# A change to a kernel

A Trainium2 kernel in Tile. Each change is traced through the code before it is run; then its result is given, and at the end why.

## The inputs

The reference program's inputs, by name, type and shape:

~~~text
x: float32 [6250, 256]
src: int32 [100000]
dst: int32 [100000]
edge_attr_64: float32 [100000, 64]
L0_gnn_We: float32 [64, 256]
L0_gnn_be: float32 [256]
L0_gnn_W1: float32 [256, 256]
L0_gnn_b1: float32 [256]
L0_gnn_W2: float32 [256, 256]
L0_gnn_b2: float32 [256]
L0_gnn_gamma: float32 [256]
L0_gnn_beta: float32 [256]
L0_mix_ln1_w: float32 [256]
L0_mix_ln1_b: float32 [256]
L0_mix_Wx: float32 [256, 256]
L0_mix_bx: float32 [256]
L0_mix_Wq: float32 [32, 32]
L0_mix_Wk: float32 [32, 32]
L0_mix_Wv: float32 [32, 32]
L0_mix_Wo: float32 [256, 256]
L0_mix_bo: float32 [256]
L0_mix_ln2_w: float32 [256]
L0_mix_ln2_b: float32 [256]
L0_mix_W1: float32 [1024, 256]
L0_mix_b1: float32 [1024]
L0_mix_W2: float32 [256, 1024]
L0_mix_b2: float32 [256]
L0_ffn_W_gat: float32 [256, 16]
L0_ffn_att_src: float32 [4, 4]
L0_ffn_att_dst: float32 [4, 4]
L0_ffn_b_gat: float32 [16]
L0_ffn_ln_gamma: float32 [16]
L0_ffn_ln_beta: float32 [16]
L0_ffn_W1: float32 [4, 256, 512]
L0_ffn_b1: float32 [4, 512]
L0_ffn_W2: float32 [4, 512, 256]
L0_ffn_b2: float32 [4, 256]
L0_ffn_edge_index: int32 [2, 131072]
~~~

## The kernel

This version passes the check below. Parts that the changes do not touch are left out, as marked.

~~~python
from contextlib import ExitStack
import concourse.bass as bass
import concourse.tile as tile
from concourse import mybir
from concourse.masks import make_identity
from concourse._compat import with_exitstack
F32 = mybir.dt.float32
BF = mybir.dt.bfloat16
I32 = mybir.dt.int32
AF = mybir.ActivationFunctionType
OP = mybir.AluOpType
AX = mybir.AxisListType
PSUM = bass.MemoryType.PSUM
DRAM = bass.MemoryType.DRAM
P = 128
D = 256
KD = D // P
EDIM = 64
MH = 1024
MC = MH // P
NX = 4
XH = 512
XC = XH // P
NH = 4
NC16 = NH * NX
ROW = NC16 + NH
KHI = 64
KEYS = KHI * P
EPS = 1e-5
BIG = 1e30
GW = 4
EG = 8
HALF = EG // 2
AHEAD = 4
HG = 8
KEYBIT = 1 << 29
CW = 64
SURE = 12 * CW * P
@with_exitstack
def gps_layer_kernel(ctx: ExitStack, tc: tile.TileContext, a: dict, out: bass.AP):
    nc = tc.nc
    N = a["x"].shape[0]
    NQ = a["eaQ"].shape[0]
    NE = a["gat_dst"].shape[0]
    NT = (N + P - 1) // P
    NG = (NT + GW - 1) // GW
    NU = NQ * EG
    NUE = a["srcT"].shape[1]
    assert NUE % 2 == 0 and NU - EG < NUE <= NU
    CG = NE // P
    assert NE % P == 0 and NT <= KHI and N <= KEYS
    def rows(t):
        return min(P, N - t * P)
    def group(g):
        t0 = g * GW
        nt = min(GW, NT - t0)
        return t0, nt, min(GW * P, N - t0 * P)
    def parts(t0, nt):
        full = sum(rows(t0 + i) == P for i in range(nt))
        got = [(P, 0, full)] if full else []
        if full < nt:
            got.append((rows(t0 + full), full, 1))
        return got
    const = ctx.enter_context(tc.tile_pool(name="const", bufs=1))
    dram = ctx.enter_context(tc.tile_pool(name="scratch", bufs=1, space=DRAM))
    psum = ExitStack()
    general = [psum.enter_context(tc.tile_pool(name="psum", bufs=4, space=PSUM))]
    pmsg = psum.enter_context(tc.tile_pool(name="pmsg", bufs=2, space=PSUM))
    pwin = psum.enter_context(tc.tile_pool(name="pwin", bufs=2, space=PSUM))
    def bank(name):
        return general[0].tile([P, 512], F32, tag="bank", name=name)
    ident = const.tile([P, P], F32, name="ident")
    make_identity(nc, ident)
    jmp = const.tile([P, P], F32, name="jmp")
    nc.gpsimd.iota(jmp, pattern=[[1, P]], base=0, channel_multiplier=-1, allow_small_or_imprecise_dtypes=True)
    below = const.tile([P, P], F32, name="below")
    nc.vector.tensor_scalar(below, jmp, 0.0, None, op0=OP.is_lt)
    above = const.tile([P, P], F32, name="above")
    nc.vector.tensor_scalar(above, jmp, 0.0, None, op0=OP.is_gt)
    iotaf = const.tile([P, P], F32, name="iotaf")
    nc.gpsimd.iota(iotaf, pattern=[[1, P]], base=0, channel_multiplier=0, allow_small_or_imprecise_dtypes=True)
    iotah = const.tile([P, P], F32, name="iotah")
# ... lines 83 to 86 left out
    pcol = const.tile([P, 1], F32, name="pcol")
    nc.gpsimd.iota(pcol, pattern=[[1, 1]], base=0, channel_multiplier=1, allow_small_or_imprecise_dtypes=True)
    ones = const.tile([P, P], F32, name="ones")
    nc.vector.memset(ones, 1.0)
    eps = const.tile([P, 1], F32, name="eps")
    nc.vector.memset(eps, EPS)
    blocks = const.tile([P, P], F32, name="blocks")
# ... lines 94 to 96 left out
    def load(name, shape, pool=const, eng=None):
        t = pool.tile(shape, a[name].dtype, name="w_" + name)
        src = a[name]
        if len(shape) == 3 and len(src.shape) == 2:
            src = src.rearrange("(k p) n -> p k n", p=P)
        (eng or nc.sync).dma_start(t, src)
        return t
    def load_row(name, n, r=P):
        t = const.tile([r, n], F32, name="r_" + name)
        src = a[name]
        nc.sync.dma_start(t, bass.AP(tensor=src.tensor, offset=src.offset, ap=[[0, r], [1, n]]))
        return t
    def load(name, shape, pool=const, eng=None):
        t = pool.tile(shape, a[name].dtype, name="w_" + name)
        src = a[name]
        if len(shape) == 3 and len(src.shape) == 2:
            src = src.rearrange("(k p) n -> p k n", p=P)
        (eng or nc.scalar).dma_start(t, src)
        return t
    def load_row(name, n, pool=const, col0=0):
        t = pool.tile([P, n], F32, name="r_" + name)
        src = a[name]
        nc.scalar.dma_start(t, bass.AP(tensor=src.tensor, offset=src.offset, ap=[[0, P], [1, n]]))
        return t
    tab_all = const.tile([P, NT, ROW], F32, name="tab_all")
    adst_all = const.tile([P, NT, 8], F32, name="adst_all")
    gate = const.tile([P, NT, NX], F32, name="gate")
    has = const.tile([P, KHI], F32, name="has")
    start_i = const.tile([P, KHI], I32, name="start_i")
    end_i = const.tile([P, KHI], I32, name="end_i")
    live = const.tile([P, 1], I32, name="live")
    hif = const.tile([P, CG], BF, name="hif")
    lof = const.tile([P, CG], BF, name="lof")
    xn_d = dram.tile([N, D], F32, name="xn_d")
    xb_d = dram.tile([N, D], F32, name="xb_d")
    xmT_d = dram.tile([NG, P, KD, GW * P], F32, name="xmT_d")
    x1_d = dram.tile([N, D], F32, name="x1_d")
    xlT_d = dram.tile([NG, P, KD, GW * P], F32, name="xlT_d")
    tab_d = dram.tile([N, ROW], F32, name="tab_d")
    late_d = dram.tile([N + P, D], F32, name="late_d")
    st_d = dram.tile([NE + P, 8], F32, name="st_d")
    srt_d = dram.tile([NE], I32, name="srt_d")
    sum_d = dram.tile([NE, ROW + NH], F32, name="sum_d")
    y_d = dram.tile([NG, P, NX, GW, D], F32, name="y_d")
    def layernorm(pool, src, dst, t0, nt):
        st = pool.tile([P, GW, 6], F32, tag="ln_st", name="ln_st")
        mv = pool.tile([P, GW, 2], F32, tag="ln_mv", name="ln_mv")
        rs = pool.tile([P, GW], F32, tag="ln_rs", name="ln_rs")
# ... lines 145 to 153 left out
    def transpose_group(src, t0, nt, evict):
        for k in range(KD):
            ps = bank("tr")
            for i in range(nt):
                r = rows(t0 + i)
                nc.tensor.transpose(ps[:, i * P:i * P + r], src[:r, i, k * P:(k + 1) * P], ident[:r, :r])
            evict(k, ps)
    def node_rows(ap, t0, r, f, n):
        b = (t0 + f) * P
        return ap[b:b + (n - 1) * P + r, :].rearrange("(t p) d -> p t d", p=r)
    def load_nodes(pool, tag, ap, t0, nt, bufs=None):
        t = pool.tile([P, GW, D], F32, tag=tag, name=tag, bufs=bufs)
        for r, f, n in parts(t0, nt):
            nc.sync.dma_start(t[:r, f:f + n, :], node_rows(ap, t0, r, f, n))
        return t
    res = ctx.enter_context(ExitStack())
    eb = res.enter_context(tc.tile_pool(name="edge_b", bufs=1))
    with tc.tile_pool(name="pa", bufs=4) as pa:
        be = load_row("be", D, eb)
        for g in range(NG):
            t0, nt, cols = group(g)
            xt = load_nodes(pa, "xt", a["x"], t0, nt)
            xn = pa.tile([P, GW, D], F32, tag="xn", name="xn")
# ... lines 177 to 182 left out
    WIN = P // 2
    srcI = eb.tile([P, NUE], I32, name="srcI")
    nc.scalar.dma_start(srcI, a["srcT"])
    we = eb.tile([P, D], F32, name="we")
    for h in range(2):
        nc.scalar.dma_start(we[h * EDIM:(h + 1) * EDIM, :], a["We"])
    rel = eb.tile([P, NU], F32, name="rel")
    early = ExitStack()
    ep = early.enter_context(tc.tile_pool(name="edge_p", bufs=1))
    dstI = ep.tile([P, NUE], I32, name="dstI")
    nc.scalar.dma_start(dstI, a["dstT"])
    base = ep.tile([P, NU], F32, name="base")
    nc.gpsimd.iota(base, pattern=[[WIN, NQ], [0, EG]], base=-WIN, channel_multiplier=0,
                   allow_small_or_imprecise_dtypes=True)
    dstF = ep.tile([P, NU], F32, name="dstF")
# ... lines 198 to 200 left out
    late = ep.tile([P, NU], F32, name="late")
# ... lines 202 to 206 left out
    anyp = ep.tile([P, 1], F32, name="anyp")
    nc.vector.tensor_reduce(anyp, late, AX.X, OP.add)
    with tc.tile_pool(name="zero", bufs=1) as zp:
        ZW = 2048
        zf = zp.tile([P, ZW], F32, name="zf")
# ... lines 212 to 217 left out
    def tile_ok(u):
        return HALF <= u < NUE
    def edge_half(ea, i):
        s, h, j = i // 4, i // 2 % 2, i % 2
        c = (2 * s + j) * P
        return ea[h * EDIM:(h + 1) * EDIM, c:c + P], we[h * EDIM:(h + 1) * EDIM, :]
    def gather_src(xg, u):
        nc.gpsimd.indirect_dma_start(
            out=xg, out_offset=None, in_=xb_d[:, :],
            in_offset=bass.IndirectOffsetOnAxis(ap=srcI[:, u:u + 1], axis=0))
    pa_ = bank("any")
    nc.tensor.matmul(pa_[0:1, 0:1], anyp, ones[:, 0:1], start=True, stop=True)
    anyi = ep.tile([1, 1], I32, name="anyi")
    nc.vector.tensor_copy(anyi, pa_[0:1, 0:1])
    n_late = nc.values_load(anyi[0:1, 0:1], min_val=0, max_val=NU * P)
    with tc.If(n_late > 0):
        with tc.tile_pool(name="late", bufs=2) as lp:
            todump = lp.tile([P, NU], F32, name="todump", bufs=1)
            nc.vector.tensor_scalar(todump, dstF, -1.0, float(N), op0=OP.mult, op1=OP.add)
            nc.vector.tensor_scalar(todump, todump, pcol, None, op0=OP.add)
            for q in range(NQ):
                ea = lp.tile([P, HALF * P], F32, tag="ea", name="ea")
                nc.sync.dma_start(ea, a["eaQ"][q])
                for i in range(EG):
# ... lines 242 to 244 left out
                    xg = lp.tile([P, D], F32, tag="xg", name="xg")
# ... lines 246 to 249 left out
                    m = lp.tile([P, D], F32, tag="m", name="m")
# ... lines 251 to 254 left out
                    S = lp.tile([P, P], F32, tag="S", name="S")
                    nc.vector.tensor_scalar(S, pt[:, :P], dstF[:, u:u + 1], None, op0=OP.is_equal)
                    B = lp.tile([P, P], F32, tag="B", name="B")
                    nc.vector.tensor_tensor(B, S, below, OP.mult)
                    cnt = lp.tile([P, 1], F32, tag="cnt", name="cnt")
# ... lines 260 to 263 left out
                    idx = lp.tile([P, 1], I32, tag="idx", name="idx")
# ... lines 265 to 267 left out
                    ag = lp.tile([P, D], F32, tag="ag", name="ag")
# ... lines 269 to 275 left out
    resid = res.enter_context(tc.tile_pool(name="resid", bufs=1))
# ... lines 277 to 280 left out
    bdq = resid.tile([P, P], F32, name="bdq")
    bdkv = resid.tile([P, 2, P], F32, name="bdkv")
# ... lines 283 to 311 left out
    wmid = resid.tile([P, KD, D], F32, name="wmid")
    kmx = resid.tile([P, KD, NG], F32, name="kmx")
    kmax = resid.tile([P, KD], F32, name="kmax")
    kmr = resid.tile([P, KD, P], F32, name="kmr")
    kva = resid.tile([P, KD, P + 1], F32, name="kva")
    rk = res.enter_context(tc.tile_pool(name="rank_b", bufs=1))
    assert CG == 1024 and NE == P * CG and N <= KEYS == 1 << 13
    keys = [rk.tile([P, CG], F32, name=f"key{i}") for i in range(2)]
    with tc.tile_pool(name="split", bufs=1) as sp:
        si = sp.tile([P, CG], I32, name="si")
        nc.scalar.dma_start(si, a["gat_src"].rearrange("(p c) -> p c", p=P))
        nc.vector.tensor_scalar(si, si, float(N - 1), None, op0=OP.min)
        di = sp.tile([P, CG], I32, name="di")
        nc.scalar.dma_start(di, a["gat_dst"].rearrange("(p c) -> p c", p=P))
        nc.vector.tensor_scalar(di, di, float(KEYS - 1), None, op0=OP.min)
        ti = sp.tile([P, CG], I32, name="ti")
# ... lines 328 to 333 left out
    pi = rk.tile([P, 1], I32, name="pi")
    nc.vector.tensor_copy(pi, pcol)
    bits = rk.tile([P, 7], F32, name="bits")
    for j in range(7):
        bi = rk.tile([P, 1], I32, name=f"bi{j}")
        nc.vector.tensor_scalar(bi, pi, j, 1, op0=OP.logical_shift_right, op1=OP.bitwise_and)
        nc.vector.tensor_copy(bits[:, j:j + 1], bi)
    sg = rk.tile([P, 7], F32, name="sg")
    nc.vector.tensor_scalar(sg, bits, -2.0, 1.0, op0=OP.mult, op1=OP.add)
    nsg = rk.tile([P, 1], F32, name="nsg")
    nc.vector.tensor_scalar(nsg, sg[:, 0:1], -1.0, None, op0=OP.mult)
    turn = rk.tile([P, 7], F32, name="turn")
    nc.vector.tensor_tensor(turn[:, 1:], sg[:, 1:], sg[:, :6], OP.mult)
    def sort():
        cur, oth = keys
        def stage(x, y, d):
            xv = x.rearrange("p (b t d) -> p b t d", t=2, d=d)
            yv = y.rearrange("p (b t d) -> p b t d", t=2, d=d)
            nc.vector.tensor_tensor(yv[:, :, 0, :], xv[:, :, 0, :], xv[:, :, 1, :], OP.min)
            nc.vector.tensor_tensor(yv[:, :, 1, :], xv[:, :, 0, :], xv[:, :, 1, :], OP.max)
        def swap(x, y):
            for h in range(2):
                ps = bank("srt")
                for b in range(4):
                    c = (4 * h + b) * P
                    nc.tensor.transpose(ps[:, b * P:(b + 1) * P], x[:, c:c + P], ident)
                nc.scalar.activation(y[:, h * 512:(h + 1) * 512], ps[:, :512], AF.Copy)
        for k in range(1, 18):
# ... lines 362 to 377 left out
            if j >= 10:
                swap(cur, oth)
                cur, oth = oth, cur
                yield
                while j >= 10:
                    stage(cur, oth, 1 << (j - 10))
                    cur, oth = oth, cur
                    j -= 1
                    yield
                swap(cur, oth)
                cur, oth = oth, cur
                yield
            while j >= 0:
                stage(cur, oth, 1 << j)
                cur, oth = oth, cur
                j -= 1
                yield
        keys[:] = [cur, oth]
    pd = res.enter_context(tc.tile_pool(name="pd", bufs=2))
    zs, hms = {}, {}
    def first_mix(g):
        t0, nt, cols = group(g)
        xn = load_nodes(pd, "xn", xn_d, t0, nt)
        y = pd.tile([P, GW, D], F32, tag="y", name="y")
        layernorm(pd, xn, y, t0, nt)
        yT = pd.tile([P, KD, GW * P], F32, tag="chT", name="yT", bufs=4)
        transpose_group(y, t0, nt, lambda k, ps: nc.vector.tensor_scalar(
            yT[:, k, :cols], ps[:, :cols], ln1w[:, k:k + 1], ln1b[:, k:k + 1], op0=OP.mult, op1=OP.add))
        yield 2 * nt
        xm = pd.tile([P, KD, GW * P], F32, tag="xm", name="xm", bufs=2)
        for o in range(KD):
            ps = bank("xmid")
            for k in range(KD):
                nc.tensor.matmul(ps[:, :cols], wx[:, k, o * P:(o + 1) * P], yT[:, k, :cols],
                                 start=k == 0, stop=k == KD - 1)
            nc.scalar.activation(xm[:, o, :cols], ps[:, :cols], AF.Identity, bias=bx[:, o:o + 1])
            pk = bank("kT")
            nc.tensor.matmul(pk[:, :cols], bdkv[:, 0, :], xm[:, o, :cols], start=True, stop=True)
            nc.vector.tensor_reduce(kmx[:, o, g:g + 1], pk[:, :cols], AX.X, OP.max)
            yield 3 * nt
        nc.sync.dma_start(xmT_d[g, :, :, :cols], xm[:, :, :cols])
    def load_xm(g, cols):
        xm = pd.tile([P, KD, GW * P], F32, tag="xm", name="xm", bufs=2)
        nc.sync.dma_start(xm[:, :, :cols], xmT_d[g, :, :, :cols])
        return xm
    def k_rows():
        nc.vector.tensor_reduce(kmax, kmx, AX.X, OP.max)
        pr = bank("kmr")
        for o in range(KD):
            nc.tensor.matmul(pr[:, o * P:(o + 1) * P], kmax[:, o:o + 1].to_broadcast([P, P]), ident,
                             start=True, stop=True)
        nc.vector.tensor_copy(kmr, pr[:, :KD * P].rearrange("p (k c) -> p k c", k=KD))
        yield 2
    def second_mix(g):
        t0, nt, cols = group(g)
        xm = load_xm(g, cols)
        ek = pd.tile([P, GW, D], F32, tag="y", name="ek").rearrange("p t (k c) -> p t k c", k=KD)
        va = pd.tile([P, GW, KD, P + 1], F32, tag="va", name="va", bufs=1)
        nc.vector.memset(va[:, :, :, P:P + 1], 1.0)
        for i in range(nt):
            r = rows(t0 + i)
            ps = bank("kvin")
            for o in range(KD):
                nc.tensor.matmul(ps[:r, o * D:(o + 1) * D], xm[:, o, i * P:i * P + r],
                                 bdkv.rearrange("p t c -> p (t c)"), start=True, stop=True)
            pv = ps.rearrange("p (k t c) -> p k t c", k=KD, t=2)
            nc.vector.tensor_sub(ek[:r, i], pv[:r, :, 0, :], kmr[:r])
            nc.scalar.activation(ek[:r, i], ek[:r, i], AF.Exp)
            nc.scalar.activation(va[:r, i, :, :P], pv[:r, :, 1, :], AF.Copy)
            yield 4
        kv = bank("kv")
        for o in range(KD):
            c = slice(o * (P + 1), (o + 1) * (P + 1))
# ... lines 451 to 456 left out
        else:
            nc.vector.tensor_add(kva, kva, kvv)
        yield 2 * nt
    def mid_weights():
        for o in range(KD):
            rd = pd.tile([P, 1], F32, tag="rd", name="rd")
            nc.vector.reciprocal(rd, kva[:, o, P:P + 1])
            kn = pd.tile([P, P], F32, tag="kn", name="kn")
            nc.vector.scalar_tensor_tensor(kn, kva[:, o, :P], rd, blocks, op0=OP.mult, op1=OP.mult)
            pt = bank("kvT")
            nc.tensor.transpose(pt[:, :P], kn, ident)
            knT = pd.tile([P, P], F32, tag="knT", name="knT")
            nc.vector.tensor_copy(knT, pt[:, :P])
            pw = bank("wmid")
            nc.tensor.matmul(pw[:, :D], knT, wo[:, o, :], start=True, stop=True)
            nc.vector.tensor_add(wmid[:, o, :], pw[:, :D], bo8)
        yield 6
    def third_mix(g):
        t0, nt, cols = group(g)
        xm = load_xm(g, cols)
        xn = load_nodes(pd, "xn", xn_d, t0, nt)
        hm = pd.tile([P, GW, D], F32, tag="hm", name="hm")
        hms[g] = hm, xn
        for i in range(nt):
            r, m0 = rows(t0 + i), i * P
            ps = bank("q")
            for o in range(KD):
                nc.tensor.matmul(ps[:r, o * P:(o + 1) * P], xm[:, o, m0:m0 + r], bdq, start=True, stop=True)
            pv = ps[:, :D].rearrange("p (h s) -> p h s", h=8)
            mx = pd.tile([P, 8], F32, tag="qmx", name="qmx")
            nc.vector.tensor_reduce(mx[:r], pv[:r], AX.X, OP.max)
            q = pd.tile([P, 8, 32], F32, tag="q", name="q", bufs=3)
            nc.vector.tensor_tensor(q[:r], pv[:r], mx[:r].unsqueeze(2).to_broadcast([r, 8, 32]), OP.subtract)
            nc.scalar.activation(q[:r], q[:r], AF.Exp)
            sm = pd.tile([P, 8], F32, tag="qsm", name="qsm")
            nc.vector.tensor_reduce(sm[:r], q[:r], AX.X, OP.add)
            nc.vector.reciprocal(sm[:r], sm[:r])
            nc.vector.tensor_tensor(q[:r], q[:r], sm[:r].unsqueeze(2).to_broadcast([r, 8, 32]), OP.mult)
            qf = q.rearrange("p h s -> p (h s)")
            pt = bank("qT")
            for o in range(KD):
                nc.tensor.transpose(pt[:, o * P:o * P + r], qf[:r, o * P:(o + 1) * P], ident[:r, :r])
            qT = pd.tile([P, KD, P], F32, tag="qT", name="qT", bufs=3)
            nc.scalar.activation(qT[:, :, :r], pt[:, :KD * P].rearrange("p (k c) -> p k c", k=KD)[:, :, :r], AF.Copy)
            yield 4
            pa_ = bank("attn")
            for o in range(KD):
                nc.tensor.matmul(pa_[:r, :D], qT[:, o, :r], wmid[:, o, :], start=o == 0, stop=o == KD - 1)
            nc.vector.tensor_add(hm[:r, i, :], pa_[:r, :D], xn[:r, i, :])
            yield 4
        y = pd.tile([P, GW, D], F32, tag="y", name="y")
        layernorm(pd, hm, y, t0, nt)
        yT = pd.tile([P, KD, GW * P], F32, tag="chT", name="yT", bufs=4)
        transpose_group(y, t0, nt, lambda k, ps: nc.vector.tensor_scalar(
            yT[:, k, :cols], ps[:, :cols], ln2w[:, k:k + 1], ln2b[:, k:k + 1], op0=OP.mult, op1=OP.add))
        yield 2 * nt
        hT = pd.tile([P, MC, GW * P], F32, tag="hT", name="hT", bufs=1)
        for c in range(MC):
            ps = bank("ffn")
            for k in range(KD):
                nc.tensor.matmul(ps[:, :cols], mw1[:, k, c * P:(c + 1) * P], yT[:, k, :cols],
                                 start=k == 0, stop=k == KD - 1)
            nc.scalar.activation(hT[:, c, :cols], ps[:, :cols], AF.Gelu, bias=mb1[:, c:c + 1])
            yield 2 * nt
        for i in range(nt):
            r = rows(t0 + i)
            ps = bank("ffn2")
            for c in range(MC):
                nc.tensor.matmul(ps[:r, :D], hT[:, c, i * P:i * P + r], mw2[:, c, :], start=c == 0, stop=c == MC - 1)
            nc.vector.tensor_add(hm[:r, i, :], hm[:r, i, :], ps[:r, :D])
            yield 16
    def graph_mlp(g):
        t0, nt, cols = group(g)
        pts = parts(t0, nt)
        hm, xn = hms.pop(g)
        z = zs.pop(g)
        x0 = load_nodes(pd, "x0", a["x"], t0, nt, bufs=1)
        zT = pd.tile([P, KD, GW * P], F32, tag="chT", name="zT", bufs=4)
        transpose_group(z, t0, nt, lambda k, ps: nc.scalar.activation(zT[:, k, :cols], ps[:, :cols], AF.Copy))
        yield 2 * nt
        h1 = pd.tile([P, KD, GW * P], F32, tag="chT", name="h1", bufs=4)
        for o in range(KD):
            ps = bank("g1")
            for k in range(KD):
                nc.tensor.matmul(ps[:, :cols], gw1[:, k, o * P:(o + 1) * P], zT[:, k, :cols],
                                 start=k == 0, stop=k == KD - 1)
            nc.scalar.activation(h1[:, o, :cols], ps[:, :cols], AF.Relu, bias=gb1[:, o:o + 1])
            yield 2 * nt
        u = z
        for i in range(nt):
            r = rows(t0 + i)
            ps = bank("g2")
            for o in range(KD):
                nc.tensor.matmul(ps[:r, :D], h1[:, o, i * P:i * P + r], gw2[:, o, :], start=o == 0, stop=False)
            nc.tensor.matmul(ps[:r, :D], ones[0:1, :r], gb2, start=False, stop=True)
            nc.vector.scalar_tensor_tensor(u[:r, i, :], ps[:r, :D], 0.0, xn[:r, i, :], op0=OP.max, op1=OP.add)
            yield 6
        v = u
        layernorm(pd, u, v, t0, nt)
        for r, f, n in pts:
            s = (slice(0, r), slice(f, f + n))
            nc.vector.tensor_tensor(v[s], v[s], gam[:r].unsqueeze(1).to_broadcast([r, n, D]), OP.mult)
            nc.vector.tensor_tensor(v[s], v[s], bet[:r].unsqueeze(1).to_broadcast([r, n, D]), OP.add)
            nc.vector.tensor_add(v[s], v[s], x0[s])
            nc.vector.tensor_add(v[s], v[s], hm[s])
            nc.sync.dma_start(node_rows(x1_d, t0, r, f, n), v[s])
        y = pd.tile([P, GW, D], F32, tag="y", name="y")
        layernorm(pd, v, y, t0, nt)
        lT = pd.tile([P, KD, GW * P], F32, tag="chT", name="lT", bufs=4)
        transpose_group(y, t0, nt, lambda k, ps: nc.scalar.activation(lT[:, k, :cols], ps[:, :cols], AF.Copy))
        nc.sync.dma_start(xlT_d[g, :, :, :cols], lT[:, :, :cols])
        yield 2 * nt
        for i in range(nt):
            t = t0 + i
            r = rows(t)
            ps = bank("hg")
            for k in range(KD):
                nc.tensor.matmul(ps[:r, :NC16], lT[:, k, i * P:i * P + r], wgat[:, k, :],
                                 start=k == 0, stop=k == KD - 1)
            nc.vector.tensor_copy(tab_all[:r, t, :NC16], ps[:r, :NC16])
        for r, f, n in pts:
            s = (slice(0, r), slice(t0 + f, t0 + f + n))
            pr_ = pd.tile([P, GW, NC16], F32, tag="pr", name="pr_")
            for att, dst in ((att_s, tab_all[s][:, :, NC16:ROW]), (att_d, adst_all[s][:, :, :NH])):
                nc.vector.tensor_tensor(pr_[:r, :n], tab_all[s][:, :, :NC16],
                                        att[:r].unsqueeze(1).to_broadcast([r, n, NC16]), OP.mult)
                nc.vector.tensor_reduce(dst, pr_[:r, :n].rearrange("p t (h e) -> p t h e", h=NH), AX.X, OP.add)
            nc.vector.memset(adst_all[s][:, :, NH:NH + 1], 1.0)
            nc.sync.dma_start(node_rows(tab_d, t0, r, f, n), tab_all[s])
        yield nt
    def node_work():
        for g in range(NG):
            for w in first_mix(g):
                yield None, w
        for w in k_rows():
            yield None, w
        for g in range(NG):
            for w in second_mix(g):
                yield None, w
        for w in mid_weights():
            yield None, w
        for g in range(NG):
            for w in third_mix(g):
                yield None, w
            yield min(2 * (g + 1) * GW, NQ - 1), None
            for w in graph_mlp(g):
                yield None, w
    WORK = (6 + 2 + 6 + 8 + 2 + 32 + 2 + 4 + 6 + 2 + 1) * NT
    ew = res.enter_context(tc.tile_pool(name="edge_w", bufs=3))
    def sums(g):
        t0, nt, cols = group(g)
        z = load_nodes(ew, "z", xn_d, t0, nt)
        zl = load_nodes(ew, "zl", late_d, t0, nt, bufs=1)
        for r, f, n in parts(t0, nt):
            s = (slice(0, r), slice(f, f + n))
            nc.vector.tensor_add(z[s], z[s], zl[s])
        zs[g] = z
    def add_sums(pw, k, p0, p1):
        if not 0 <= k < NT:
            return
        p1 = min(p1, rows(k))
        if p0 < p1:
            z = zs[k // GW]
            nc.vector.tensor_add(z[p0:p1, k % GW, :], z[p0:p1, k % GW, :], pw[p0:p1, :D])
    def block(q):
        ea = ew.tile([P, HALF * P], F32, tag="ea", name="ea")
        nc.sync.dma_start(ea, a["eaQ"][q])
        S = ew.tile([P, EG, P], F32, tag="S", name="S", bufs=2)
        slots = iotaf if q % 2 else iotah
        nc.vector.tensor_tensor(S, slots.unsqueeze(1).to_broadcast([P, EG, P]),
                                rel[:, q * EG:(q + 1) * EG].unsqueeze(2).to_broadcast([P, EG, P]), OP.is_equal)
        return ea, S
    def gather_pair(u):
        xg = ew.tile([P, 2, D], F32, tag="xg", name="xg", bufs=AHEAD + 2)
        for j in range(2):
            gather_src(xg[:, j, :], u + j)
        return xg
    def block_messages(q, ea, xgs):
        ms = {}
        for s in range(2):
            tiles = [i for i in range(4 * s, 4 * s + 4) if tile_ok(q * EG + i)]
            ps = {i // 2: pmsg.tile([P, 2, D], F32, tag="msg", name="msg") for i in tiles if i % 2 == 0}
            for i in sorted(tiles, key=lambda i: (i % 2, i)):
                lh, rh = edge_half(ea, i)
                nc.tensor.matmul(ps[i // 2][:, i % 2, :], lh, rh, start=True, stop=True)
            for k in sorted(ps):
                m = ew.tile([P, 2, D], F32, tag="m", name="m", bufs=5)
                nc.vector.tensor_add(m, ps[k], xgs.pop(q * EG + 2 * k))
                nc.scalar.activation(m, m, AF.Relu)
                ms[k] = m
        return ms
    def block_sums(q, S, ms):
        pw = pwin.tile([P, 512], F32, tag="win", name="win")
        todo = [i for i in range(EG) if tile_ok(q * EG + i)]
        for i in todo:
            nc.tensor.matmul(pw[:, :D], S[:, i, :], ms[i // 2][:, i % 2, :],
                             start=i == todo[0], stop=i == todo[-1])
        if q % 2:
            add_sums(pw, q // 2, 0, P)
        else:
            add_sums(pw, q // 2 - 1, P // 2, P)
            add_sums(pw, q // 2, 0, P // 2)
# ... lines 659 to 663 left out
    done, blocked, before = 0, None, None
    for u in heads[:AHEAD]:
        xgs[u] = gather_pair(u)
    gathered = min(AHEAD, len(heads))
    for q in range(NQ + 1):
        if q < NQ:
            for g in range(NG):
                if g not in zs and q == max(0, 2 * g * GW - 2):
                    sums(g)
            if q + 1 < NQ:
                blocks_[q + 1] = block(q + 1)
            used = sum(1 for u in heads if u < (q + 1) * EG)
            while gathered < min(used + AHEAD, len(heads)):
                xgs[heads[gathered]] = gather_pair(heads[gathered])
                gathered += 1
            ea, S = blocks_.pop(q)
            ms = block_messages(q, ea, xgs)
        if before is not None:
            block_sums(*before)
        before = (q, S, ms) if q < NQ else None
        next(sorting, None)
        next(sorting, None)
        while q == NQ or done * NQ < WORK * (q + 1):
            if blocked is not None and blocked > q - 1:
                break
            need, w = next(nodes, (None, None))
            blocked = need
            if need is None and w is None:
                break
            done += w or 0
    for _ in sorting:
        pass
    srcS = rk.tile([P, CG], I32, name="srcS")
    nc.vector.tensor_scalar(srcS, keys[0].bitcast(I32), KEYS - 1, None, op0=OP.bitwise_and)
    nc.sync.dma_start(srt_d.rearrange("(p c) -> p c", p=P), srcS)
    firstd = rk.tile([P, 1], I32, name="firstd")
    nc.vector.tensor_scalar(firstd, keys[0].bitcast(I32)[:, 0:1], 13, KEYS - 1,
                            op0=OP.logical_shift_right, op1=OP.bitwise_and)
    nc.vector.tensor_scalar(live, firstd, float(N), None, op0=OP.is_lt)
    res.close()
    psum.close()
    general[0] = ctx.enter_context(tc.tile_pool(name="psum2", bufs=8, space=PSUM))
    ROWM = ROW + NH
    chunks = [(o, CW) for o in range(0, SURE, CW * P)] + [(o, CW // 2) for o in range(SURE, NE, CW // 2 * P)]
    sec = ctx.enter_context(ExitStack())
    pe = sec.enter_context(tc.tile_pool(name="pe", bufs=1))
    pc = sec.enter_context(tc.tile_pool(name="pc", bufs=3))
    srcs = pe.tile([P, CG], I32, name="srcs")
# ... lines 712 to 715 left out
    car = [pe.tile([ROW, 1], F32, name=f"car{i}") for i in range(3)]
    for c, v in zip(car, (0.0, -BIG, 0.0)):
        nc.vector.memset(c, v)
    def gather_rows(o, w):
        G = pc.tile([P, w, ROWM], F32, tag=f"G{w}", name="G", bufs=6 if w == CW else 3)
        for c in range(w):
            nc.gpsimd.indirect_dma_start(
                out=G[:, c, :ROW], out_offset=None, in_=tab_d[:, :],
                in_offset=bass.IndirectOffsetOnAxis(ap=srcs[:, place[o] + c:place[o] + c + 1], axis=0))
        return G
    def carried(T, DD, k, op0, op1, before):
        ps = bank("cT")
        nc.tensor.transpose(ps[:k, :P], T[:, :k], ident)
        nc.tensor.transpose(ps[:k, P:2 * P], DD[:, :k], ident)
        td = pc.tile([ROW, 2 * P], F32, tag="td", name="td")
        nc.vector.tensor_copy(td[:k, :], ps[:k, :2 * P])
        run = pc.tile([ROW, P + 1], F32, tag="run", name="run")
        nc.vector.tensor_copy(run[:k, 0:1], before[:k, :])
        nc.vector.tensor_tensor_scan(run[:k, 1:], td[:k, P:], td[:k, :P], before[:k, :], op0=op0, op1=op1)
        nc.vector.tensor_copy(before[:k, :], run[:k, P:P + 1])
        pb = bank("cB")
        nc.tensor.transpose(pb[:, :k], run[:k, :P], ident[:k, :k])
        cr = pc.tile([P, ROW], F32, tag="cr", name="cr")
        nc.vector.tensor_copy(cr[:, :k], pb[:, :k])
        return cr
    def attend(o, w, G):
        A = pc.tile([P, w, 8], F32, tag=f"A{w}", name="A")
        nc.sync.dma_start(A, st_d[o:o + w * P, :].rearrange("(p w) k -> p w k", p=P))
        def tl(name, *shape):
            return pc.tile([P] + list(shape), F32, tag=f"{name}{w}", name=name, bufs=2)
# ... lines 746 to 751 left out
        nfb = tl("nfb", 1)
        nc.vector.tensor_scalar(nfb, nf, BIG, -BIG, op0=OP.mult, op1=OP.add)
        T = tl("T", ROW)
        DD = tl("DD", ROW)
        S = tl("S", ROW, w)
        for h in range(NH):
            nc.vector.tensor_tensor_scan(S[:, h, :], keep, A[:, :, h], 0.0, op0=OP.mult, op1=OP.add)
        nc.vector.tensor_copy(T[:, :NH], S[:, :NH, w - 1])
        nc.vector.tensor_copy(DD[:, :NH], nf.to_broadcast([P, NH]))
        ca = carried(T, DD, NH, OP.mult, OP.add, car[0])
        for h in range(NH):
            nc.vector.tensor_tensor_scan(S[:, h, :], keep, A[:, :, h], ca[:, h:h + 1], op0=OP.mult, op1=OP.add)
        ee = tl("ee", NH, w)
        nc.vector.tensor_add(ee, G[:, :, NC16:ROW].rearrange("p c h -> p h c"), S[:, :NH, :])
        nc.vector.scalar_tensor_tensor(ee, ee, 0.2, ee, op0=OP.mult, op1=OP.max)
        for h in range(NH):
            nc.vector.tensor_tensor_scan(S[:, h, :], nb, ee[:, h, :], -BIG, op0=OP.add, op1=OP.max)
        T2 = tl("T2", NH)
        nc.vector.tensor_copy(T2, S[:, :NH, w - 1])
        D2 = tl("D2", NH)
        nc.vector.tensor_copy(D2, nfb.to_broadcast([P, NH]))
        cm = carried(T2, D2, NH, OP.add, OP.max, car[1])
        M = tl("M", NH, w + 1)
        nc.vector.tensor_copy(M[:, :, 0], cm[:, :NH])
        for h in range(NH):
            nc.vector.tensor_tensor_scan(M[:, h, 1:], nb, ee[:, h, :], cm[:, h:h + 1], op0=OP.add, op1=OP.max)
        nc.vector.tensor_copy(G[:, :, ROW:].rearrange("p c h -> p h c"), M[:, :, 1:])
        dk = tl("dk", NH, w)
        nc.vector.tensor_sub(dk, M[:, :, :w], M[:, :, 1:])
        dl = tl("dl", NH)
        nc.vector.tensor_sub(dl, M[:, :, 0], M[:, :, w])
# ... lines 783 to 785 left out
        nc.scalar.activation(dl, dl, AF.Exp)
        nc.vector.tensor_tensor(dk, dk, keep.unsqueeze(1).to_broadcast([P, NH, w]), OP.mult)
        nc.vector.tensor_scalar(dl, dl, nf, None, op0=OP.mult)
        nc.vector.tensor_sub(ee, ee, M[:, :, 1:])
        nc.scalar.activation(ee, ee, AF.Exp)
        nc.vector.tensor_copy(G[:, :, NC16:ROW].rearrange("p c h -> p h c"), ee)
        for h in range(NH):
            x = G[:, :, h * NX:(h + 1) * NX]
            nc.vector.tensor_tensor(x, x, ee[:, h, :].unsqueeze(2).to_broadcast([P, w, NX]), OP.mult)
        head = [c // NX for c in range(NC16)] + list(range(NH))
        for c in range(ROW):
            nc.vector.tensor_tensor_scan(S[:, c, :], dk[:, head[c], :], G[:, :, c], 0.0, op0=OP.mult, op1=OP.add)
        nc.vector.tensor_copy(T, S[:, :, w - 1])
        nc.vector.tensor_copy(DD[:, :NC16].rearrange("p (h e) -> p h e", h=NH),
                              dl.unsqueeze(2).to_broadcast([P, NH, NX]))
        nc.vector.tensor_copy(DD[:, NC16:ROW], dl)
        cs = carried(T, DD, ROW, OP.mult, OP.add, car[2])
        for c in range(ROW):
            nc.vector.tensor_tensor_scan(G[:, :, c], dk[:, head[c], :], G[:, :, c], cs[:, c:c + 1],
                                         op0=OP.mult, op1=OP.add)
        nc.sync.dma_start(sum_d[o:o + w * P, :].rearrange("(p w) k -> p w k", p=P), G)
    def places():
        hist = bank("hist")
        iotar = ph.tile([P, P, HG], BF, name="iotar")
        nc.vector.tensor_copy(iotar, iotaf.unsqueeze(2).to_broadcast([P, P, HG]))
        for c0 in range(0, CG, HG):
            lo = phw.tile([P, P, HG], BF, tag="oh_lo", name="oh_lo")
            nc.vector.tensor_tensor(lo, iotar, lof[:, c0:c0 + HG].unsqueeze(1).to_broadcast([P, P, HG]),
                                    OP.is_equal)
            hi = phw.tile([P, KHI, HG], BF, tag="oh_hi", name="oh_hi")
            nc.vector.tensor_tensor(hi, iotar[:, :KHI, :],
                                    hif[:, c0:c0 + HG].unsqueeze(1).to_broadcast([P, KHI, HG]), OP.is_equal)
            for i in range(HG):
                nc.tensor.matmul(hist[:KHI, :P], hi[:, :, i], lo[:, :, i],
                                 start=c0 + i == 0, stop=c0 + i == CG - 1)
        hs = ph.tile([KHI, P], F32, name="hs")
        nc.vector.tensor_copy(hs, hist[:KHI, :P])
        inc = ph.tile([KHI, P], F32, name="inc")
        nc.vector.tensor_tensor_scan(inc, ones[:KHI, :], hs, 0.0, op0=OP.mult, op1=OP.add)
        off = bank("off")
        nc.tensor.matmul(off[:KHI, 0:1], above[:KHI, :KHI], inc[:, P - 1:P], start=True, stop=True)
        offs = ph.tile([KHI, 1], F32, name="offs")
        nc.vector.tensor_copy(offs, off[:KHI, 0:1])
        start = ph.tile([KHI, P], F32, name="start")
        nc.vector.tensor_sub(start, inc, hs)
        nc.vector.tensor_scalar(start, start, offs, None, op0=OP.add)
        tp = bank("tp")
        nc.tensor.transpose(tp[:, :KHI], start, ident[:KHI, :KHI])
        nc.tensor.transpose(tp[:, P:P + KHI], hs, ident[:KHI, :KHI])
        stT = ph.tile([P, KHI], F32, name="stT")
        nc.vector.tensor_copy(stT, tp[:, :KHI])
        degT = ph.tile([P, KHI], F32, name="degT")
        nc.vector.tensor_copy(degT, tp[:, P:P + KHI])
        nc.vector.tensor_scalar(has, degT, 1.0, None, op0=OP.min)
        last = ph.tile([P, KHI], F32, name="last")
        nc.vector.tensor_add(last, stT, degT)
        nc.vector.scalar_tensor_tensor(end_i, last, -1.0, has, op0=OP.add, op1=OP.mult)
        dump = ph.tile([P, 1], F32, name="dump")
        nc.vector.tensor_scalar(dump, pcol, float(NE), None, op0=OP.add)
        gap = ph.tile([P, KHI], F32, name="gap")
        nc.vector.tensor_scalar(gap, stT, dump, None, op0=OP.subtract)
        nc.vector.tensor_mul(gap, gap, has)
        nc.vector.tensor_scalar(start_i, gap, dump, None, op0=OP.add)
    def experts():
        w1s, w2s = [], []
        for e in range(NX):
            w1e = pfw.tile([P, KD, XH], F32, name=f"ew1_{e}")
            nc.sync.dma_start(w1e, a["eW1"][e].rearrange("(k p) n -> p k n", p=P))
            w1s.append(w1e)
            w2e = pfw.tile([P, XC, D], F32, name=f"ew2_{e}")
            nc.sync.dma_start(w2e, a["eW2"][e].rearrange("(k p) n -> p k n", p=P))
            w2s.append(w2e)
        b1 = load("eb1", [P, NX * XC], pfw, nc.sync)
        b2 = pfw.tile([P, NX, D], F32, name="b2")
        nc.sync.dma_start(b2, bass.AP(tensor=a["eb2"].tensor, offset=a["eb2"].offset, ap=[[0, P], [D, NX], [1, D]]))
        for g in range(NG):
            t0, nt, cols = group(g)
            lT = pf.tile([P, KD, GW * P], F32, tag="lT", name="lT")
            nc.sync.dma_start(lT[:, :, :cols], xlT_d[g, :, :, :cols])
            for e in range(NX):
                hT = pf.tile([P, XC, GW * P], F32, tag="hT", name="hT")
                for c in range(XC):
                    ps = bank("e1")
                    for k in range(KD):
                        nc.tensor.matmul(ps[:, :cols], w1s[e][:, k, c * P:(c + 1) * P], lT[:, k, :cols],
                                         start=k == 0, stop=k == KD - 1)
                    nc.scalar.activation(hT[:, c, :cols], ps[:, :cols], AF.Gelu,
                                         bias=b1[:, e * XC + c:e * XC + c + 1])
                yo = pf.tile([P, GW, D], F32, tag="yo", name="yo", bufs=3)
                for i in range(nt):
                    r = rows(t0 + i)
                    ps = bank("e2")
                    for c in range(XC):
                        nc.tensor.matmul(ps[:r, :D], hT[:, c, i * P:i * P + r], w2s[e][:, c, :],
                                         start=c == 0, stop=c == XC - 1)
                    nc.vector.tensor_add(yo[:r, i, :], ps[:r, :D], b2[:r, e, :])
                for r, f, n in parts(t0, nt):
                    nc.sync.dma_start(y_d[g, :r, e, f:f + n, :], yo[:r, f:f + n, :])
                yield
    with tc.tile_pool(name="pfw", bufs=1) as pfw, tc.tile_pool(name="pf", bufs=2) as pf, \
            tc.tile_pool(name="ph", bufs=1) as ph, tc.tile_pool(name="phw", bufs=2) as phw:
        sure = chunks[:SURE // (CW * P)]
        work = experts()
        places_after, scatter_after = 0, 3
        got = {}
        for j, (o, w) in enumerate(sure):
            got[o] = gather_rows(o, w)
            if j == places_after:
                places()
            if j == scatter_after:
                for t in range(NT):
                    r = rows(t)
                    nc.gpsimd.indirect_dma_start(
                        out=st_d[:, :], out_offset=bass.IndirectOffsetOnAxis(ap=start_i[:r, t:t + 1], axis=0),
                        in_=adst_all[:r, t, :], in_offset=None)
            if j >= scatter_after:
                for o2 in [x for x in got if x < o]:
                    attend(o2, w, got.pop(o2))
            for _ in range(-(-NX * NG // len(sure))):
                next(work, None)
        for _ in work:
            pass
        for o2 in list(got):
            attend(o2, CW, got.pop(o2))
    for i, (o, w) in enumerate(chunks[len(sure):]):
        p = o // CG
        n_here = nc.values_load(live[p:p + 1, 0:1], min_val=0, max_val=1)
        with tc.If(n_here > 0):
            attend(o, w, gather_rows(o, w))
    sec.close()
    with tc.tile_pool(name="pg", bufs=1) as pg, tc.tile_pool(name="py", bufs=5) as py:
        ys = {}
        def load_y(g):
            t0, nt, cols = group(g)
            y = py.tile([P, NX, GW, D], F32, tag="y", name="y")
            for r, f, n in parts(t0, nt):
                nc.sync.dma_start(y[:r, :, f:f + n, :], y_d[g, :r, :, f:f + n, :])
            ac = py.tile([P, GW, D], F32, tag="ac", name="ac")
            for r, f, n in parts(t0, nt):
                nc.sync.dma_start(ac[:r, f:f + n, :], node_rows(x1_d, t0, r, f, n))
            ys[g] = y, ac
        gm = pg.tile([P, NT, ROWM], F32, name="gm")
        nc.vector.memset(gm, 0.0)
        for t in range(NT):
            r = rows(t)
            nc.gpsimd.indirect_dma_start(
                out=gm[:r, t, :], out_offset=None, in_=sum_d[:, :],
                in_offset=bass.IndirectOffsetOnAxis(ap=end_i[:r, t:t + 1], axis=0))
        ge = gm[:, :, :ROW]
        ae = gm[:, :, ROW:]
        def tl(name, k):
            return pg.tile([P, NT, k], F32, name=name)
        hb = has[:, :NT].unsqueeze(2).to_broadcast([P, NT, NH])
        es = tl("es", NH)
        nc.vector.tensor_add(es, tab_all[:, :, NC16:ROW], adst_all[:, :, :NH])
        nc.vector.scalar_tensor_tensor(es, es, 0.2, es, op0=OP.mult, op1=OP.max)
        no = pg.tile([P, NT], F32, name="no")
        nc.vector.tensor_scalar(no, has[:, :NT], BIG, -BIG, op0=OP.mult, op1=OP.add)
        w1 = tl("w1", NH)
        nc.vector.tensor_tensor(w1, ae[:, :, :NH], hb, OP.mult)
        nc.vector.tensor_tensor(w1, w1, no.unsqueeze(2).to_broadcast([P, NT, NH]), OP.add)
        mm = tl("mm", NH)
        nc.vector.tensor_max(mm, w1, es)
# ... lines 949 to 952 left out
        den = tl("den", NH)
        nc.vector.tensor_mul(den, ge[:, :, NC16:ROW], w1)
        nc.vector.tensor_add(den, den, es)
        nc.vector.tensor_scalar(den, den, 1e-16, None, op0=OP.add)
# ... lines 957 to 961 left out
        for h in range(NH):
            s = slice(h * NX, (h + 1) * NX)
            nc.vector.tensor_tensor(sc[:, :, s], ge[:, :, s], w1[:, :, h:h + 1].to_broadcast([P, NT, NX]), OP.mult)
            nc.vector.tensor_tensor(s2[:, :, s], tab_all[:, :, s], es[:, :, h:h + 1].to_broadcast([P, NT, NX]), OP.mult)
        def by_row(x, row, op):
            nc.vector.tensor_tensor(x, x, row.unsqueeze(1).to_broadcast([P, NT, NC16]), op)
        def by_node(x, col, op, k):
            nc.vector.tensor_tensor(x, x, col.unsqueeze(2).to_broadcast([P, NT, k]), op)
        nc.vector.tensor_add(sc, sc, s2)
        by_row(sc, b_gat, OP.add)
        mean = pg.tile([P, NT], F32, name="mean")
# ... lines 973 to 976 left out
        var = pg.tile([P, NT], F32, name="var")
# ... lines 978 to 989 left out
        bt = pg.tile([P, NT], F32, name="bt")
# ... lines 991 to 995 left out
        nc.vector.tensor_scalar(rk, rk, 2.0, None, op0=OP.is_lt)
        nc.vector.tensor_reduce(mean, s4, AX.X, OP.max)
        by_node(s4, mean, OP.subtract, NX)
        nc.scalar.activation(s4, s4, AF.Exp)
# ... lines 1000 to 1003 left out
        for g in range(NG):
            load_y(g)
            t0, nt, cols = group(g)
            y, ac = ys.pop(g)
            for i in range(nt):
                r = rows(t0 + i)
# ... lines 1010 to 1014 left out
def layout(x, src, dst, edge_attr_64, **w):
# ... lines 1016 to 1020 left out
    def cols(v):
        return v.reshape(-1, P).T
    E = np.asarray(dst).size
    NQ = -(-(E + EG // 2 * P) // (EG * P))
    def edges(v, pad):
        full = np.full(((EG // 2 + -(-E // P)) * P,), pad, np.asarray(v).dtype)
        full[EG // 2 * P:EG // 2 * P + E] = np.asarray(v)
        return full.reshape(-1, P).T
# ... lines 1029 to 1031 left out
    ei = ffn["edge_index"]
    got = {
        "x": np.asarray(x), "srcT": edges(src, 0), "dstT": edges(dst, -1), "eaQ": ea,
        "We": gnn["We"], "be": gnn["be"][None], "gW1": gnn["W1"], "gb1": cols(gnn["b1"]),
# ... lines 1036 to 1044 left out
    }
    return {k: np.ascontiguousarray(v) for k, v in got.items()}
def program(arrays):
    import concourse.bacc as bacc
    nc = bacc.Bacc("TRN2", target_bir_lowering=False, num_devices=1)
    aps = {k: nc.dram_tensor(f"in_{k}", v.shape, mybir.dt.from_np(v.dtype), kind="ExternalInput").ap()
           for k, v in arrays.items()}
    out = nc.dram_tensor("out", arrays["x"].shape, F32, kind="ExternalOutput").ap()
    with tile.TileContext(nc) as tc:
        gps_layer_kernel(tc, aps, out)
    return nc
def kernel(**inputs):
    from concourse.bass_utils import run_bass_kernel_spmd
    arrays = layout(**inputs)
    nc = program(arrays)
    r = run_bass_kernel_spmd(nc, [{f"in_{k}": v for k, v in arrays.items()}], core_ids=[0])
    return r.results[0]["out"]
~~~

## The check

Each version is built for the chip and then run in the instruction-level simulator with its race detector on. The run must end, and the outputs must be finite and agree with the reference within bounds. A version can fail by a data race, a semaphore race, a deadlock, NaN or inf, wrong values, a read of memory that it has not written, or a refusal by the build. The simulator fills memory that was never written with NaN and refuses most reads of bytes that still belong to an earlier tile. Tile gives a tile its slot at its first write; tiles of one tag take their slots in the order in which the code first writes them, while other ready work may be reordered; a deadlock over slots is found when the kernel is built.

## Change 1, to the kernel above

~~~diff
--- before.py
+++ after.py
@@ -724,6 +724,7 @@
                 in_offset=bass.IndirectOffsetOnAxis(ap=srcs[:, place[o] + c:place[o] + c + 1], axis=0))
         return G
     def carried(T, DD, k, op0, op1, before):
+        yield
         ps = bank("cT")
         nc.tensor.transpose(ps[:k, :P], T[:, :k], ident)
         nc.tensor.transpose(ps[:k, P:2 * P], DD[:, :k], ident)
@@ -733,6 +734,7 @@
         nc.vector.tensor_copy(run[:k, 0:1], before[:k, :])
         nc.vector.tensor_tensor_scan(run[:k, 1:], td[:k, P:], td[:k, :P], before[:k, :], op0=op0, op1=op1)
         nc.vector.tensor_copy(before[:k, :], run[:k, P:P + 1])
+        yield
         pb = bank("cB")
         nc.tensor.transpose(pb[:, :k], run[:k, :P], ident[:k, :k])
         cr = pc.tile([P, ROW], F32, tag="cr", name="cr")
@@ -758,7 +760,7 @@
             nc.vector.tensor_tensor_scan(S[:, h, :], keep, A[:, :, h], 0.0, op0=OP.mult, op1=OP.add)
         nc.vector.tensor_copy(T[:, :NH], S[:, :NH, w - 1])
         nc.vector.tensor_copy(DD[:, :NH], nf.to_broadcast([P, NH]))
-        ca = carried(T, DD, NH, OP.mult, OP.add, car[0])
+        ca = yield from carried(T, DD, NH, OP.mult, OP.add, car[0])
         for h in range(NH):
             nc.vector.tensor_tensor_scan(S[:, h, :], keep, A[:, :, h], ca[:, h:h + 1], op0=OP.mult, op1=OP.add)
         ee = tl("ee", NH, w)
@@ -770,7 +772,7 @@
         nc.vector.tensor_copy(T2, S[:, :NH, w - 1])
         D2 = tl("D2", NH)
         nc.vector.tensor_copy(D2, nfb.to_broadcast([P, NH]))
-        cm = carried(T2, D2, NH, OP.add, OP.max, car[1])
+        cm = yield from carried(T2, D2, NH, OP.add, OP.max, car[1])
         M = tl("M", NH, w + 1)
         nc.vector.tensor_copy(M[:, :, 0], cm[:, :NH])
         for h in range(NH):
@@ -799,27 +801,37 @@
         nc.vector.tensor_copy(DD[:, :NC16].rearrange("p (h e) -> p h e", h=NH),
                               dl.unsqueeze(2).to_broadcast([P, NH, NX]))
         nc.vector.tensor_copy(DD[:, NC16:ROW], dl)
-        cs = carried(T, DD, ROW, OP.mult, OP.add, car[2])
+        cs = yield from carried(T, DD, ROW, OP.mult, OP.add, car[2])
         for c in range(ROW):
             nc.vector.tensor_tensor_scan(G[:, :, c], dk[:, head[c], :], G[:, :, c], cs[:, c:c + 1],
                                          op0=OP.mult, op1=OP.add)
         nc.sync.dma_start(sum_d[o:o + w * P, :].rearrange("(p w) k -> p w k", p=P), G)
     def places():
         hist = bank("hist")
+        half = CG // 2
         iotar = ph.tile([P, P, HG], BF, name="iotar")
         nc.vector.tensor_copy(iotar, iotaf.unsqueeze(2).to_broadcast([P, P, HG]))
-        for c0 in range(0, CG, HG):
+        for c0 in range(0, half, HG // 2):
+            cs = [c0, half + c0]
             lo = phw.tile([P, P, HG], BF, tag="oh_lo", name="oh_lo")
-            nc.vector.tensor_tensor(lo, iotar, lof[:, c0:c0 + HG].unsqueeze(1).to_broadcast([P, P, HG]),
-                                    OP.is_equal)
             hi = phw.tile([P, KHI, HG], BF, tag="oh_hi", name="oh_hi")
-            nc.vector.tensor_tensor(hi, iotar[:, :KHI, :],
-                                    hif[:, c0:c0 + HG].unsqueeze(1).to_broadcast([P, KHI, HG]), OP.is_equal)
-            for i in range(HG):
-                nc.tensor.matmul(hist[:KHI, :P], hi[:, :, i], lo[:, :, i],
-                                 start=c0 + i == 0, stop=c0 + i == CG - 1)
+            pair = lambda f: f.rearrange("p (b c) -> p b c", b=2)[:, :, c0:c0 + HG // 2]
+            for oh, f, n in ((lo, lof, P), (hi, hif, KHI)):
+                nc.vector.tensor_tensor(
+                    oh.rearrange("p k (b c) -> p k b c", b=2), iotar[:, :n].rearrange("p k (b c) -> p k b c", b=2),
+                    pair(f).unsqueeze(1).to_broadcast([P, n, 2, HG // 2]), OP.is_equal)
+            for i in range(HG // 2):
+                for b in range(2):
+                    nc.tensor.matmul(hist[b * KHI:(b + 1) * KHI, :P], hi[:, :, b * HG // 2 + i],
+                                     lo[:, :, b * HG // 2 + i], start=c0 + i == 0, stop=c0 + i == half - 1)
+        both = ph.tile([P, P], F32, name="both")
+        nc.vector.tensor_copy(both, hist[:, :P])
+        fold = ph.tile([P, KHI], F32, name="fold")
+        nc.vector.tensor_add(fold, ident[:, :KHI], ident[:, KHI:])
+        ph_ = bank("hsum")
+        nc.tensor.matmul(ph_[:KHI, :P], fold, both, start=True, stop=True)
         hs = ph.tile([KHI, P], F32, name="hs")
-        nc.vector.tensor_copy(hs, hist[:KHI, :P])
+        nc.vector.tensor_copy(hs, ph_[:KHI, :P])
         inc = ph.tile([KHI, P], F32, name="inc")
         nc.vector.tensor_tensor_scan(inc, ones[:KHI, :], hs, 0.0, op0=OP.mult, op1=OP.add)
         off = bank("off")
@@ -886,11 +898,14 @@
             tc.tile_pool(name="ph", bufs=1) as ph, tc.tile_pool(name="phw", bufs=2) as phw:
         sure = chunks[:SURE // (CW * P)]
         work = experts()
-        places_after, scatter_after = 0, 3
-        got = {}
+        scatter_after = 3
+        active, waiting = [], []
+        def turn():
+            next(work, None)
+            active[:] = [x for x in active if next(x, True) is None]
         for j, (o, w) in enumerate(sure):
-            got[o] = gather_rows(o, w)
-            if j == places_after:
+            waiting.append((o, w, gather_rows(o, w)))
+            if j == 0:
                 places()
             if j == scatter_after:
                 for t in range(NT):
@@ -898,20 +913,22 @@
                     nc.gpsimd.indirect_dma_start(
                         out=st_d[:, :], out_offset=bass.IndirectOffsetOnAxis(ap=start_i[:r, t:t + 1], axis=0),
                         in_=adst_all[:r, t, :], in_offset=None)
-            if j >= scatter_after:
-                for o2 in [x for x in got if x < o]:
-                    attend(o2, w, got.pop(o2))
             for _ in range(-(-NX * NG // len(sure))):
-                next(work, None)
+                turn()
+                if j > scatter_after and len(waiting) > 1 and len(active) < 3:
+                    active.append(attend(*waiting.pop(0)))
+        while active or waiting:
+            turn()
+            if waiting and len(active) < 3:
+                active.append(attend(*waiting.pop(0)))
         for _ in work:
             pass
-        for o2 in list(got):
-            attend(o2, CW, got.pop(o2))
     for i, (o, w) in enumerate(chunks[len(sure):]):
         p = o // CG
         n_here = nc.values_load(live[p:p + 1, 0:1], min_val=0, max_val=1)
         with tc.If(n_here > 0):
-            attend(o, w, gather_rows(o, w))
+            for _ in attend(o, w, gather_rows(o, w)):
+                pass
     sec.close()
     with tc.tile_pool(name="pg", bufs=1) as pg, tc.tile_pool(name="py", bufs=5) as py:
         ys = {}
~~~

### Trace

1. Hunks in order.
- `carried` gains two `yield`s: one before `bank("cT")`, one before `bank("cB")`. It touches psum2 tag "bank" (8 bufs), pc tags td, run and cr (3 bufs), and `car[i]`.
- `attend` takes its three carries with `yield from`, so it becomes a generator. Its tiles come from `tl`, tags `f"{name}{w}"`, bufs=2.
- `places` splits the histogram into two 512-column halves, writing partitions 0–63 and 64–127 of one bank, then folds them with a matmul. New names: `half`, `cs`, `pair`, `both`, `fold`, `ph_`.
- The driver keeps `active` (up to 3 generators) and `waiting`. `turn()` steps the experts and each active generator once.
- The `tc.If` tail drains `attend` in a plain loop.

2. Generator protocol: `next(x, True) is None` keeps a generator that yielded (None) and drops an exhausted one (True). `yield from` returns `cr`. Six yields split a chunk into seg0 to seg6. The tail loop runs `attend` to its end inside the If. These are sound Python.

3. Does `def turn()` break `turn = rk.tile([P, 7]...)`? Both are the same local of the kernel. If the left-out body of `sort` uses the tile, it does so before `for _ in sorting: pass` finishes, and that stands well before the new def. Closed by that line.

4. Are the carries `car[0..2]` still chained in chunk order? A generator is appended after `turn()` runs, so each chunk trails its predecessor by at least one segment. Within a turn the list is walked oldest first. Chunk 0 runs seg1 (the `car[0]` update) in the turn in which chunk 1 runs seg0, and chunk 1's seg1 comes a turn later. The same spacing holds for `car[1]` in seg3 and `car[2]` in seg5. `before[:k, :]` is read and overwritten inside one segment, with no yield between. The values are chained correctly.

5. Histogram arithmetic: for c0=0, the columns are 0–3 and 512–515; for c0=256, they are 256–259 and 768–771; for c0=508, they are 508–511 and 1020–1023. `start` holds at c0+i=0 for each b, and `stop` at 508+3=511. Each half gets 512 matmuls, 1024 in all, matching CG. `hi[:, :, b * HG // 2 + i]` is index 0–3 for b=0 and 4–7 for b=1, matching the `(b c)` split.

6. Do two open groups in one bank clear each other? M=64 at partition 0 covers quadrants 0–1, and at partition 64 quadrants 2–3. The Trainium skill's page "PSUM — Partial Sum Buffer" says that the first matmul of a group clears bits over the bank and the quadrants written only, and that groups in different quadrants are independent. Both use K=128, so these are column tiles, not different row tiles. No clash.

7. Fold: `ident[:, :KHI] + ident[:, KHI:]` is 1 at p=m and at p=m+64. The matmul with lhsT `fold` [128,64] and rhs `both` [128,128] gives the sum of the halves in [64,128]. `hist` has all 128 rows of `[:, :P]` written. The counts are small integers. Operands are SBUF in, PSUM out; legal. SBUF growth is 512+256 bytes per partition.

8. Data order into `attend`: the scatter to `st_d` is emitted at j=3, the appends in the for loop need `j > scatter_after`, and the drain loop's appends and the tail stand after that loop, so every read of `st_d` comes after it in the code. Closed by that condition and that order.

9. Now slots. How many chunks are live at once? At j=4 `waiting` holds 5. Call the first appending turn t: `turn()` steps nothing active, then chunk 0 is appended. Turn t+1 runs chunk 0 seg0 and appends chunk 1. Turn t+2 runs chunk 0 seg1 and chunk 1 seg0, and appends chunk 2, since `len(active)` is 2. With one turn per j, the appends fall at j=4, 5, 6 with 5 waiting each time, so the spacing is the same. Three chunks are active, while `tl` gives bufs=2.

10. Emission by turn:
- t+3: chunk 0 seg2, chunk 1 seg1, chunk 2 seg0.
- t+4: chunk 0 seg3, chunk 1 seg2, chunk 2 seg1.
- t+5: chunk 0 seg4, chunk 1 seg3, chunk 2 seg2.
- t+6: chunk 0 seg5, chunk 1 seg4, chunk 2 seg3.

11. Tag "T64": `T = tl("T", ROW)` is first written in seg0 by `nc.vector.tensor_copy(T[:, :NH], S[:, :NH, w - 1])`. Chunks 0 and 1 take the two slots. Chunk 2's T, at t+3, needs chunk 0's slot. When is that released? `T` is written again in seg4 by `nc.vector.tensor_copy(T, S[:, :, w - 1])` and last read in seg5, by the transpose in `cs = yield from carried(T, DD, ROW, ...)`, emitted at t+6. So chunk 2's first write of T must follow chunk 0's seg5 transposes.

12. Late emission alone need not block, since other ready work may be reordered and chunk 0 does not consume chunk 2's data. The question is whether chunk 0's seg5 transpose is held back by something of chunk 2. It is the first write of a tile `ps = bank("cT")`, tag "bank". Chunk 2's seg1, at t+4, also does `ps = bank("cT")` and writes it first with `nc.tensor.transpose(ps[:k, :P], T[:, :k], ident)`. Tiles of one tag are first written in code order, so chunk 2's seg1 bank at t+4 precedes chunk 0's seg5 bank at t+6.

13. The chain closes: chunk 2's cT transpose needs chunk 2's T written; that write needs chunk 0's T slot; that slot needs chunk 0's seg5 transpose; that transpose opens a "bank" tile queued behind chunk 2's cT tile. The 8 PSUM buffers do not help, as the hold is the order in the tag, not the count. Even before seg5, chunk 0's seg4 `bank("cB")` at t+5 stands behind chunk 2's seg1 bank, and so do the experts' later "e1" and "e2" banks.

14. Could T escape by an earlier release? `T` is one tile object through seg0 to seg5, and DD too: `nc.vector.tensor_copy(DD[:, NC16:ROW], dl)` is in seg4 and its transpose in seg5. S is likewise written in seg0 and read in seg4, with bufs=2. The left-out lines of `attend` cannot shorten the printed use of T. In the old code `attend` ran whole before the next began, so chunk 2's tiles came after all of chunk 0's banks.

15. G slots, briefly: 6 buffers; a seventh gather at j=6 needs chunk 0's end, which does not itself need a later G. No separate cycle there.

16. Weighing: histogram, carries and data order hold. The cycle between the two-slot "T64" tag and the ordered "bank" tag arises from the driver's third active chunk and does not depend on timing. It would be met while the slots are assigned, before any value is computed. The forecast is a deadlock found by the build.

Verdict before the run: it deadlocks (chance of passing: 7 in 100).

### Result

The version deadlocked.

~~~text
DeadlockException: Deadlock detected!
Tile G_40348 (needed by I-40351, InstDMACopy from kernel.py::722) is waiting for a slot of tag 'G64' of pool 'pc' (bufs=6); all of that tag's slots are held by G_35674, G_37679, G_38089, G_38499, G_39056, G_39599.
Tile keep_39500 (needed by I-39501, InstTensorScalarPtr from kernel.py::749) is waiting for a slot of tag 'keep64' of pool 'pc' (bufs=2); all of that tag's slots are held by keep_39339, keep_39410.
Tile nb_39502 (needed by I-39503, InstTensorScalarPtr from kernel.py::751) is waiting for a slot of tag 'nb64' of pool 'pc' (bufs=2); all of that tag's slots are held by nb_39341, nb_39412.
Tile lT_40702 (needed by I-40703, InstDMACopy from kernel.py::876) is waiting for a slot of tag 'lT' (without tag= or offset=, a tile's tag is its name) of pool 'pf' (bufs=2); all of that tag's slots are held by lT_39517, lT_40154.
Tile run_39962 (needed by I-39963, InstTensorCopy from kernel.py::734) is waiting for a slot of tag 'run' (without tag= or offset=, a tile's tag is its name) of pool 'pc' (bufs=3); all of that tag's slots are held by run_39567, run_39595, run_39891.
Tile A_40683 (needed by I-40684, InstDMACopy from kernel.py::745) is waiting for a slot of tag 'A64' of pool 'pc' (bufs=3); all of that tag's slots are held by A_39498, A_40233, A_40329.
If the tiles on a line above must be live at the same time, raise bufs= for their tag or give some of them another tag.
  line 1076, in kernel: nc = program(arrays)
  line 1070, in program: with tile.TileContext(nc) as tc:
~~~

## Trying a fix

Steps 9 to 13 found it. The message meets it first at keep_39500 and nb_39502, chunk 2's likely tiles, with bufs=2 filled by 39339/39410 and 39341/39412. The admission limit must match `tl`; two active chunks need no added SBUF, unlike a third slot.

~~~diff
--- before.py
+++ after.py
@@ -916,9 +916,9 @@
             for _ in range(-(-NX * NG // len(sure))):
                 turn()
-                if j > scatter_after and len(waiting) > 1 and len(active) < 3:
+                if j > scatter_after and len(waiting) > 1 and len(active) < 2:
                     active.append(attend(*waiting.pop(0)))
         while active or waiting:
             turn()
-            if waiting and len(active) < 3:
+            if waiting and len(active) < 2:
                 active.append(attend(*waiting.pop(0)))
         for _ in work:
~~~

Chunk k+2 is now appended only after chunk k has run its last segment, so no two-slot tile waits for a later bank tile. At most two run tiles wait for their cB transpose, against three slots. Later gathers may wait for a G64 slot, but the chunks that free those slots need no later gather. No tile grows. The remaining risk is a fault in the split histogram, which the failed build hid; its printed arithmetic holds. Chance of passing: 87 in 100.

The patched version passed the check.

The run confirms that a limit of two active chunks removes the deadlock; the patched version was not run on a chip. The patch cures the fault, and two chunks still interleave. It gives up the third chunk's overlap. The other place to mend is `bufs=2` in `tl`, where three slots might keep that overlap for more SBUF; no run tried that. The forecast's reading of the histogram agrees with the pass, though no run tested that hunk alone.

## Why change 1 failed

The deciding rule comes from the stated check: tiles of one tag are first written in code order. With a third chunk active, the oldest chunk's seg4 `pb = bank("cB")` stands behind the third chunk's seg1 `ps = bank("cT")`. The third chunk's transpose there needs `T`, computed from its `keep`, and the oldest chunk frees the `keep` slot only after its seg4 `cB` transpose. Before the change each `attend` was emitted whole, so no younger bank tile could stand in front.

On a chip. The build stops while the instructions are being ordered, so no program exists and nothing reaches a chip.

The trace in hindsight. Steps 9 to 13 decided it: three active chunks, two slots and the code order of "bank". The cause is real, and the hold on T64 follows from the code, but step 16 names only that later tag: the message lists `keep64` and `nb64`, and no T64. The lines that first write `keep` and `nb` are left out, so that these tiles are taken before `T` rests on the message and on the printed scan that reads `keep`. The printed last read of `keep` is in seg4, so the cycle already closes at seg4's `bank("cB")`, which step 13 mentions second.

Step 15 holds: the seventh gather waits on six held slots without a cycle of its own. Step 9's one turn per j was only an assumption; the third chunk's `keep` tile is numbered before the sixth G tile, so likely all three chunks started in one j. Step 3 holds wherever the left-out lines of `sort` use the tile, provided that `sorting`, set in left-out lines, is that generator.

Step 1 is loose in saying of `attend` that "Its tiles come from `tl`": `A` is a plain `pc.tile` with the pool's three buffers. The patched version's pass shows no fault in the histogram or in the carry order in the simulator, the latter with two chunks active rather than three.

To carry over. When run-to-completion bodies become interleaved generators, compare the number active with `bufs` of every tag held across a yield, and check whether an older body must open a tile of a shared ordered tag after a younger one has opened its own.
